# A change to a kernel

A Trainium2 kernel in raw Bass. Each change is traced through the code before it is run; then its result is given, and at the end why.

## The inputs

The reference program's inputs, by name, type and shape:

~~~text
x: float32 [128, 128, 128]
adj: float32 [128, 128]
L0_gnn_W1: float32 [256, 128]
L0_gnn_b1: float32 [256]
L0_gnn_g1: float32 [256]
L0_gnn_be1: float32 [256]
L0_gnn_W2: float32 [128, 256]
L0_gnn_b2: float32 [128]
L0_gnn_g2: float32 [128]
L0_gnn_be2: float32 [128]
L1_gnn_Wg0: float32 [128, 128]
L1_gnn_bg0: float32 [128]
L1_gnn_Wg1: float32 [128, 128]
L1_gnn_bg1: float32 [128]
L1_gnn_Wih: float32 [4, 512, 128]
L1_gnn_Whh: float32 [4, 512, 128]
L1_gnn_bih: float32 [4, 512]
L1_gnn_bhh: float32 [4, 512]
~~~

## The kernel

This version passes the check below. Parts that the changes do not touch are left out, as marked.

~~~python
from collections import namedtuple
from contextlib import ExitStack
import concourse.bass as bass
from concourse import mybir
F32 = mybir.dt.float32
F16 = mybir.dt.float16
ALU = mybir.AluOpType
ACT = mybir.ActivationFunctionType
P = 128
B = 128
HID = 256
HALVES = HID // P
COLS = B * P
CB = 4
CH = CB * P
CHUNKS = B // CB
UNROLL = 4
GB = 16
GC = GB * P
GCH = GB // CB
GROUPS = B // GB
EPS = 1e-5
WS = 64.0
HS = 256.0
MAX_SKIP = 4
WSL = MAX_SKIP * 4 * P // CHUNKS
GATE = {"i": 0, "f": 1, "g": 2, "o": 3}
BANK = {"i": 0, "g": 1, "f": 2, "o": 3}
Unit = namedtuple("Unit", "thread p s c b0 nb nw n k gate0")
def lstm_units(thread, plan):
    units, gate0 = [], 0
# ... lines 32 to 36 left out
X_UNITS, X_GATES = lstm_units("x", [(1, 1, j, CB * j, CB) for j in range(GCH)]
                              + [(2, 1, c, 8 * c, 8) for c in range(2)]
                              + [(2, 2, c, 8 * c, 8) for c in range(2)])
Y_UNITS, Y_GATES = lstm_units("y", [(3, s, c, 8 * c, 8) for s in (1, 2, 3) for c in range(2)]
                              + [(4, s, 0, 0, GB) for s in (1, 2, 3, 4)])
NX, NY = len(X_UNITS), len(Y_UNITS)
def unit(p, s, c=0):
    return next(u for u in X_UNITS + Y_UNITS if (u.p, u.s, u.c) == (p, s, c))
def gates(u):
    return "igo" if u.s == 1 else "figo"
def gate_no(u, q):
    return u.gate0 + gates(u).index(q) + 1
ORDER = [("norm1", 0), ("norm1", 1), ("norm1", 2), ("norm1", 3), unit(3, 1, 0), ("pair", 0), ("pair", 1),
         unit(3, 1, 1), ("pair", 2), ("pair", 3), unit(3, 2, 0), ("agg1", 0), ("agg1", 1), unit(3, 2, 1), ("agg1", 2), ("agg1", 3),
         ("lin1", 0), ("lin1", 1), unit(3, 3, 0), ("lin1", 2), ("lin1", 3), ("lin2", 0), ("lin2", 1),
         unit(3, 3, 1), ("lin2", 2), ("lin2", 3), ("agg2", 0), ("agg2", 1), ("agg2", 2), ("agg2", 3),
         unit(4, 1), unit(1, 1, 0), unit(1, 1, 1), unit(4, 2), unit(1, 1, 2), unit(1, 1, 3),
         unit(2, 1, 0), unit(4, 3), unit(2, 1, 1), unit(2, 2, 0), unit(4, 4), unit(2, 2, 1),
         ("norm2", 0), ("norm2", 1), ("norm2", 2), ("norm2", 3),
         ("store", 0), ("store", 1), ("store", 2), ("store", 3)]
def thread_of(item):
    return item.thread if isinstance(item, Unit) else "y" if item[0] in ("norm2", "store") else "x"
def gnn_kernel(nc, xn, adj, adjT, W1T, W2T, vec1, vec2, Wg0, Wg1, bg0, bg1, WihT, WhhT, bih, bhh,
               consts, out):
    ctx = ExitStack()
    with ctx:
        def sb(name, shape, dt=F32):
            return ctx.enter_context(nc.sbuf_tensor(name, shape, dt))
        def sem(name):
            return ctx.enter_context(nc.semaphore(name))
        z = sb("z", [P, HALVES, COLS])
        late = z[:, 1, :]
        def carve(at, n, dt=F32):
            return late[:, at:at + n] if dt is F32 else late[:, at:at + n].bitcast(dt)
        x1 = carve(0, 2 * GC).rearrange("p (t c) -> p t c", t=2)
        opA = carve(4096, GC, F16).rearrange("p (l c) -> p l c", l=2)
        opB = carve(6144, GC, F16).rearrange("p (l c) -> p l c", l=2)
        H = carve(8192, 2 * GC, F16).rearrange("p (t l c) -> p t l c", t=2, l=2)
        xin = carve(12288, GCH * CH).rearrange("p (j c) -> p j c", j=GCH)
        yT = carve(14336, GCH * CH).rearrange("p (j c) -> p j c", j=GCH)
        gbuf = {t: sb(f"gbuf_{t}", [P, 2, 4, CH]) for t in "xy"}
        cell = {t: sb(f"cell_{t}", [P, 2, CH]) for t in "xy"}
        hst = {t: sb(f"hst_{t}", [P, 2, 2, CH], F16) for t in "xy"}
        wst = gbuf["x"][:, :, :, :].rearrange("p a q c -> p (a q c)").rearrange("p (m c) -> p m c", m=2)
        W = sb("W", [P, 2, 2, MAX_SKIP * 4 * P], F16)
        xa = gbuf["y"][:, :, :, :].rearrange("p a q c -> p (a q) c")
        x_ring, agg = xa[:, 0:4, :], xa[:, 4:6, :]
        w1 = sb("w1", [P, HID])
        w2 = sb("w2", [P, HALVES, P])
        v1 = sb("v1", [P, 3, HALVES])
        v2 = sb("v2", [P, 3])
        cst = sb("cst", [P, P + 8])
        ident = cst[:, 0:P]
        adj_n = sb("adj_n", [P, P])
        adj_t = sb("adj_t", [P, P])
        wg = sb("wg", [P, 2, P])
        bgr = sb("bgr", [P, 2, P])
        bi = sb("bi", [P, 2, MAX_SKIP * 4])
        gbias = sb("gbias", [P, MAX_SKIP * 4])
        ahat = sb("ahat", [P, P])
        adjh = sb("adjh", [P, 2, P], F16)
        wgh = sb("wgh", [P, 2, 2, P], F16)
        idh = sb("idh", [P, P], F16)
        bias1_w = sb("bias1_w", [P, P], F16)
        bias1_x = sb("bias1_x", [P, CB, P], F16)
        bias2_w = sb("bias2_w", [P, P], F16)
        bias2_x = sb("bias2_x", [P, CB, P], F16)
        early = cell["x"][:, :, :].rearrange("p a (q c) -> p (a q) c", c=P)
        tmp, ones, zero = early[:, 0:4, :], early[:, 4, :], early[:, 5, :]
        tmph = sb("tmph", [P, 2, P], F16)
        minus_half = sb("minus_half", [P, CB])
        sm = sb("sm", [P, 6])
        mark = sb("mark", [P, GCH + 2])
        stats1 = sb("stats1", [P, HALVES, CHUNKS, 6])
        stats2 = stats1[:, 0, :, :]
        mv1 = sb("mv1", [P, HALVES, 2])
        mv2 = sb("mv2", [P, 1, 2])
        bn1 = sb("bn1", [P, 4, HALVES])
        bn2 = sb("bn2", [P, 4, 1])
        lst = {t: sb(f"lst_{t}", [P, GCH, CB, 6]) for t in "xy"}
        lmv = {t: sb(f"lmv_{t}", [P, GCH, 5, CB]) for t in "xy"}
        lrs = {t: sb(f"lrs_{t}", [P, GCH, CB]) for t in "xy"}
        ps = ctx.enter_context(nc.psum_tensor("ps", [P, 8, CH], F32))
        bank0 = {"x": 0, "y": 4}
        ld_adj, ld_w1, ld_misc, ld_lstm = sem("ld_adj"), sem("ld_w1"), sem("ld_misc"), sem("ld_lstm")
        ld_x = [sem(f"ld_x{i}") for i in range(UNROLL)]
        ld_xin = [sem(f"ld_xin{i}") for i in range(GCH)]
        pre_d, pre_a, pre_p, pre_t = sem("pre_d"), sem("pre_a"), sem("pre_p"), sem("pre_t")
# ... lines 125 to 127 left out
        bn1_d, bn1_p = sem("bn1_d"), sem("bn1_p")
        r_act, o_mm, o_cp, o_st = sem("r_act"), sem("o_mm"), sem("o_cp"), sem("o_st")
        bn2_d, bn2_p = sem("bn2_d"), sem("bn2_p")
        yT_a, tr_t, y_d, st_d, mv_d, rs_p, x1_d, x1h_a, x1l_p = (
            sem(n) for n in ("yT_a", "tr_t", "y_d", "st_d", "mv_d", "rs_p", "x1_d", "x1h_a", "x1l_p"))
        agg1_t, lin1_t, lin2_t, agg2_t = (sem(n) for n in ("agg1_t", "lin1_t", "lin2_t", "agg2_t"))
        vh_a, rh_a, sh_a, h0h_a = (sem(n) for n in ("vh_a", "rh_a", "sh_a", "h0h_a"))
        vl_d, rl_d, sl_d, h0l_d = (sem(n) for n in ("vl_d", "rl_d", "sl_d", "h0l_d"))
        fin_t, y2_d, st2_d, mv2_d, rs2_p, o_d = (
            sem(n) for n in ("fin_t", "y2_d", "st2_d", "mv2_d", "rs2_p", "o_d"))
        stored = [sem(f"stored{j}") for j in range(GCH)]
        g_t = {t: sem(f"g_t_{t}") for t in "xy"}
        g_a = {t: sem(f"g_a_{t}") for t in "xy"}
        ig_d = {t: sem(f"ig_d_{t}") for t in "xy"}
        fc_p = {t: sem(f"fc_p_{t}") for t in "xy"}
        c_d = {t: sem(f"c_d_{t}") for t in "xy"}
        tc_a = {t: sem(f"tc_a_{t}") for t in "xy"}
        h_d = {t: sem(f"h_d_{t}") for t in "xy"}
        hi_d = {t: sem(f"hi_d_{t}") for t in "xy"}
        lo_p = {t: sem(f"lo_p_{t}") for t in "xy"}
        UNITS = {"x": NX, "y": NY}
        NGATES = {"x": X_GATES, "y": Y_GATES}
        F_PER_GROUP = {"x": 2, "y": 7}
        def chunk_no(g, j):
            return g * GCH + (j + 1)
        def unit_no(g, u):
            return g * UNITS[u.thread] + (u.k + 1)
        def gate_count(g, u, q):
            return g * NGATES[u.thread] + gate_no(u, q)
        def f_no(g, u):
            units = X_UNITS if u.thread == "x" else Y_UNITS
            return g * F_PER_GROUP[u.thread] + sum(w.s > 1 for w in units[:u.k + 1])
        def before(u):
            return (X_UNITS if u.thread == "x" else Y_UNITS)[u.k - 1]
        def cols(j):
            return slice(j * CH, (j + 1) * CH)
# ... lines 164 to 168 left out
        def gate_buf(u, q):
            return gbuf[u.thread][:, u.k % 2, BANK[q], 0:u.n]
# ... lines 171 to 173 left out
            return folded(hst[u.thread][:, u.c, part, 0:u.n], u)
        block = ctx.enter_context(nc.Block())
        def turns(eng, body):
            body(0, None)
            with eng.Fori(1, GROUPS) as g:
                body(g, g - 1)
            body(None, GROUPS - 1)
        @block.sync
        def _(sp):
            for dst, src in ((adj_n[:], adj), (adj_t[:], adjT), (cst[:], consts)):
                sp.dma_start(dst, src).then_inc(ld_adj, 16)
            sp.dma_start(w1[:], W1T).then_inc(ld_w1, 16)
            for i in range(UNROLL):
                sp.dma_start(x_ring[:, i, :], xn[:, cols(i)]).then_inc(ld_x[i], 16)
            for dst, src in ((v1[:], vec1), (v2[:], vec2), (w2[:], W2T), (wg[:, 0, :], Wg0), (wg[:, 1, :], Wg1),
                             (bgr[:, 0, :], bg0), (bgr[:, 1, :], bg1), (bi[:, 0, :], bih), (bi[:, 1, :], bhh)):
                sp.dma_start(dst, src).then_inc(ld_misc, 16)
            sp.dma_start(wst[:, 0, :], WihT).then_inc(ld_lstm, 16)
# ... lines 192 to 196 left out
            sp.wait_ge(o_mm, CHUNKS)
            for j in range(GCH):
                sp.dma_start(xin[:, j, :], xn[:, cols(j)]).then_inc(ld_xin[j], 16)
            def stores(gy):
                for item in ORDER:
                    if isinstance(item, Unit):
                        continue
                    kind, j = item
                    if kind == "store":
                        sp.wait_ge(o_d, gy * GCH + (GCH + j + 1))
                        sp.dma_start(out[:, bass.ds(gy * GC + j * CH, CH)], x1[:, gy % 2, cols(j)]).then_inc(stored[j], 16)
            def prefetch(g):
                for j in range(GCH):
                    sp.wait_ge(x1_d, chunk_no(g, j))
                    sp.dma_start(xin[:, j, :], xn[:, bass.ds(g * GC + (GC + j * CH), CH)]).then_inc(ld_xin[j], 16)
            prefetch(0)
            with sp.Fori(1, GROUPS - 1) as g:
                prefetch(g)
                stores(g - 1)
            stores(GROUPS - 2)
            stores(GROUPS - 1)
            for j in range(GCH):
                sp.wait_ge(stored[j], 16 * (GROUPS + 1))
        @block.tensor
        def _(pe):
            def mm(o, w, m, start, stop):
                return pe.matmul(o, w, m, start=start, stop=stop, skip_group_check=True)
            pe.wait_ge(ld_adj, 48)
            pe.wait_ge(pre_p, 2)
            mm(ps[:, 1, 0:P], ones, adj_t[:], True, True).then_inc(pre_t, 1)
            pe.wait_ge(pre_d, 6)
            pe.transpose(ps[:, 0, 0:P], tmp[:, 1, :], ident).then_inc(pre_t, 1)
            pe.wait_ge(pre_d, 8)
            pe.wait_ge(ld_w1, 16)
            def aggregate(n, i):
                k = n * UNROLL + i
                pe.wait_ge(ld_x[i], n * 16 + 16)
                if not (isinstance(k, int) and k < 2):
                    pe.wait_ge(agg_cp, k - 1)
                for b in range(CB):
                    last = mm(ps[:, i % 2, b * P:(b + 1) * P], x_ring[:, i, b * P:(b + 1) * P], ahat[:], True, True)
                last.then_inc(agg_mm, 1)
            def hidden(n, i):
                k = n * UNROLL + i
# ... lines 241 to 246 left out
            def turn_a(n):
                aggregate(n, 0)
                for i in range(1, UNROLL):
                    aggregate(n, i)
                    hidden(n, i - 1)
                hidden(n, UNROLL - 1)
# ... lines 253 to 316 left out
                    if n == 0:
                        pe.wait_ge(lo_p[t], unit_no(g, unit(u.p, u.s - 1, u.c)))
                    mm(o, w[0], h[1], False, True).then_inc(g_t[t], 1)
            def turn_c(gx, gy):
                for item in ORDER:
                    g = gx if thread_of(item) == "x" else gy
                    if g is None:
                        continue
                    if isinstance(item, Unit):
                        lstm(g, item)
                        continue
                    kind, j = item
                    o = ps[:, j, :]
                    if kind == "norm1":
                        if not isinstance(g, int):
                            pe.wait_ge(g_a["x"], g * X_GATES)
                        pe.wait_ge(yT_a, chunk_no(g, j))
                        for b in range(CB):
                            last = pe.transpose(o[:, b * P:(b + 1) * P], yT[:, j, b * P:(b + 1) * P], ident)
                        last.then_inc(tr_t, 1)
                    elif kind == "agg1":
                        pe.wait_ge(x1h_a, chunk_no(g, j))
# ... lines 339 to 345 left out
                        mm(o, wgh[:, 0, 0, :], opB[:, 1, cols(j)], False, True).then_inc(lin1_t, 1)
                    elif kind == "lin2":
                        pe.wait_ge(rl_d, chunk_no(g, j))
                        mm(o, bias2_w[:], bias2_x[:, :, :].rearrange("p b c -> p (b c)"), True, False)
                        node_products(o, opA, wgh[:, 1, :, :], j, False).then_inc(lin2_t, 1)
                    elif kind == "agg2":
                        pe.wait_ge(sl_d, chunk_no(g, j))
# ... lines 353 to 364 left out
        def _(act):
            a = nc.scalar.activation
            act.wait_ge(ld_adj, 48)
            a(adjh[:, 0, :], adj_t[:], ACT.Copy, scale=WS).then_inc(pre_a, 1)
            act.wait_ge(ld_misc, 144)
            a(wgh[:, :, 0, :], wg[:], ACT.Copy, scale=WS).then_inc(pre_a, 1)
            a(idh[:], ident, ACT.Copy, scale=1.0 / HS).then_inc(pre_a, 1)
            def turn_a(n):
                for step in range(UNROLL + 1):
                    if step < UNROLL:
                        i = step
                        k = n * UNROLL + i
                        act.wait_ge(agg_mm, k + 1)
                        if not (isinstance(k, int) and k < 2):
                            act.wait_ge(z_mm, k - 1)
                        a(agg[:, i % 2, :], ps[:, i % 2, :], ACT.Copy).then_inc(agg_cp, 1)
                    if step:
                        i = step - 1
                        k = n * UNROLL + i
                        act.wait_ge(z_mm, k + 1)
                        a(z[:, :, bass.ds(n * (UNROLL * CH) + i * CH, CH)],
                          ps[:, 2 + 2 * (i % 2):4 + 2 * (i % 2), :], ACT.Copy).then_inc(z_cp, 1)
                        if isinstance(n, int) and step == 1:
                            act.wait_ge(ld_lstm, 32)
                        s = bass.ds(n * (UNROLL * WSL) + i * WSL, WSL)
                        a(W[:, :, 0, s], wst[:, :, s], ACT.Copy, scale=WS).then_inc(w_hi, 1)
# ... lines 391 to 401 left out
            def lstm(g, u):
                t = u.thread
                if u.k >= 2:
                    act.wait_ge(lo_p[t], g * UNITS[t] + (u.k - 1))
                scale = 1.0 / (WS * (WS if u.p == 1 else HS))
                for q in gates(u):
                    act.wait_ge(g_t[t], gate_count(g, u, q))
                    at = (u.p - 1) * 4 + GATE[q]
                    a(gate_buf(u, q), ps[:, bank0[t] + BANK[q], 0:u.n], ACT.Tanh if q == "g" else ACT.Sigmoid,
                      bias=gbias[:, at:at + 1], scale=scale).then_inc(g_a[t], 1)
                act.wait_ge(c_d[t], unit_no(g, u))
                a(gate_buf(u, "i"), cell[t][:, u.c % 2, 0:u.n], ACT.Tanh).then_inc(tc_a[t], 1)
            def turn_c(gx, gy):
                for item in ORDER:
                    g = gx if thread_of(item) == "x" else gy
                    if g is None:
                        continue
                    if isinstance(item, Unit):
                        lstm(g, item)
                        continue
                    kind, j = item
                    if kind == "norm1":
                        if not isinstance(g, int):
                            act.wait_ge(o_d, g * GCH - (GCH - 1) + j)
                        a(yT[:, j, :], z[:, 0, bass.ds(g * GC + j * CH, CH)], ACT.Identity,
                          bias=bn2[:, 3, 0:1], scale=bn2[:, 2, 0:1]).then_inc(yT_a, 1)
                    elif kind == "pair":
                        act.wait_ge(x1_d, chunk_no(g, j))
                        a(opA[:, 0, cols(j)], x1[:, g % 2, cols(j)], ACT.Copy).then_inc(x1h_a, 1)
                    elif kind == "agg1":
                        act.wait_ge(agg1_t, chunk_no(g, j))
                        a(opB[:, 0, cols(j)], ps[:, j, :], ACT.Copy, scale=1.0 / WS).then_inc(vh_a, 1)
# ... lines 434 to 444 left out
        def _(dve):
            v = nc.vector
            dve.wait_ge(ld_adj, 48)
            v.tensor_tensor(tmp[:, 0, :], adj_n[:], ident, ALU.add).then_inc(pre_d, 1)
            v.tensor_tensor(tmp[:, 2, :], adj_t[:], ident, ALU.add).then_inc(pre_d, 1)
            dve.wait_ge(pre_d, 2)
            v.reduce_sum(sm[:, 0:1], tmp[:, 0, :], mybir.AxisListType.X)
            v.reduce_sum(sm[:, 1:2], tmp[:, 2, :], mybir.AxisListType.X)
# ... lines 453 to 458 left out
            dve.wait_ge(pre_p, 3)
            v.tensor_scalar(tmp[:, 1, :], tmp[:, 0, :], sm[:, 5:6], None, ALU.mult).then_inc(pre_d, 1)
            dve.wait_ge(pre_t, 2)
            v.tensor_scalar(ahat[:], ps[:, 0, 0:P], sm[:, 5:6], None, ALU.mult).then_inc(pre_d, 1)
            def low(o, full, high, scale):
                return v.scalar_tensor_tensor(out=o, in0=full, scalar=scale, in1=high, op0=ALU.mult, op1=ALU.subtract)
            dve.wait_ge(pre_a, 1)
            low(adjh[:, 1, :], adj_t[:], adjh[:, 0, :], WS)
            pick = cst[:, P:P + 8]
            v.tensor_copy(tmp[:, 0, :], ps[:, 1, 0:P]).then_inc(pre_d, 1)
            dve.wait_ge(ld_misc, 144)
# ... lines 470 to 487 left out
            dve.wait_ge(pre_p, 3)
            v.tensor_scalar(bias2_w[:], zero, pick[:, 6:7], WS, ALU.add, ALU.mult)
            dve.wait_ge(pre_a, 2)
            low(wgh[:, :, 1, :], wg[:], wgh[:, :, 0, :], WS)
            def turn_a(n):
                for i in range(UNROLL):
                    dve.wait_ge(w_hi, n * UNROLL + (i + 1))
                    dve.wait_ge(z_cp, n * UNROLL + (i + 1))
                    s = bass.ds(n * (UNROLL * WSL) + i * WSL, WSL)
                    low(W[:, :, 1, s], wst[:, :, s], W[:, :, 0, s], WS).then_inc(w_lo, 1)
                    for h in range(HALVES):
                        last = v.bn_stats(stats1[:, h, bass.ds(n * UNROLL + i, 1), :].rearrange("p a s -> p (a s)"),
                                          z[:, h, bass.ds(n * (UNROLL * CH) + i * CH, CH)])
                    last.then_inc(z_st, 1)
# ... lines 502 to 529 left out
            batchnorm(o_cp, [stats2[:, :, :].rearrange("p k s -> p (k s)")], mv2, bn2,
                      (v2[:, 0:1], v2[:, 1:2], v2[:, 2:3]), bn2_d, bn2_p)
            v.memset(mark[:, GCH:GCH + 1], 0.0).then_inc(y2_d, GCH)
            v.memset(mark[:, GCH + 1:GCH + 2], 0.0).then_inc(o_d, GCH)
            def lstm(g, u):
                t = u.thread
                c = cell[t][:, u.c % 2, 0:u.n]
                dve.wait_ge(g_a[t], gate_count(g, u, "g"))
                if u.s == 1:
                    v.tensor_tensor(c, gate_buf(u, "i"), gate_buf(u, "g"), ALU.mult).then_inc(c_d[t], 1)
                else:
                    v.tensor_tensor(gate_buf(u, "g"), gate_buf(u, "i"), gate_buf(u, "g"), ALU.mult).then_inc(ig_d[t], 1)
                    dve.wait_ge(ig_d[t], f_no(g, u))
                    dve.wait_ge(fc_p[t], f_no(g, u))
                    v.tensor_tensor(c, gate_buf(u, "g"), gate_buf(u, "f"), ALU.add).then_inc(c_d[t], 1)
                dve.wait_ge(tc_a[t], unit_no(g, u))
                v.scalar_tensor_tensor(out=gate_buf(u, "g"), in0=gate_buf(u, "o"), scalar=HS, in1=gate_buf(u, "i"),
                                       op0=ALU.mult, op1=ALU.mult).then_inc(h_d[t], 1)
                dve.wait_ge(h_d[t], unit_no(g, u))
                v.tensor_copy(h_out(g, u, 0), folded(gate_buf(u, "g"), u)).then_inc(hi_d[t], 1)
            def norm_stats(t, g, y, j, y_s, y_done, st_s, mv_s):
                dve.wait_ge(y_s, y_done)
                for b in range(CB):
                    last = v.bn_stats(lst[t][:, j, b, :], y[:, b * P:(b + 1) * P])
                last.then_inc(st_s, 1)
                mean_e, m2_e, mean_o, m2_o = (lst[t][:, j, :, k] for k in (1, 2, 4, 5))
                mean, diff, m2, sq, ve = (lmv[t][:, j, k, :] for k in range(5))
                dve.wait_ge(st_s, chunk_no(g, j))
                v.tensor_tensor(diff, mean_e, mean_o, ALU.subtract)
                v.scalar_tensor_tensor(out=m2, in0=m2_e, scalar=P * EPS, in1=m2_o, op0=ALU.add,
                                       op1=ALU.add).then_inc(mv_s, 1)
                dve.wait_ge(mv_s, g * (3 * GCH) + (3 * j + 1))
                v.scalar_tensor_tensor(out=mean, in0=diff, scalar=-0.5, in1=mean_e, op0=ALU.mult, op1=ALU.add)
                v.scalar_tensor_tensor(out=sq, in0=diff, scalar=0.25, in1=diff, op0=ALU.mult,
                                       op1=ALU.mult).then_inc(mv_s, 1)
                dve.wait_ge(mv_s, g * (3 * GCH) + (3 * j + 2))
                v.scalar_tensor_tensor(out=ve, in0=m2, scalar=1.0 / P, in1=sq, op0=ALU.mult,
                                       op1=ALU.add).then_inc(mv_s, 1)
            def norm_apply(t, g, y, o, j, rs_s, o_s):
                dve.wait_ge(rs_s, chunk_no(g, j))
                for b in range(CB):
                    at = slice(b * P, (b + 1) * P)
                    last = v.tensor_scalar(o[:, at], y[:, at], lmv[t][:, j, 0, b:b + 1], lrs[t][:, j, b:b + 1],
                                           ALU.subtract, ALU.mult)
                last.then_inc(o_s, 1)
            def conv_low(g, j, high_s, o_s, o, scalar, op):
                dve.wait_ge(high_s, chunk_no(g, j))
                v.scalar_tensor_tensor(out=o[:, 1, cols(j)], in0=ps[:, j, :], scalar=scalar, in1=o[:, 0, cols(j)],
                                       op0=op, op1=ALU.subtract).then_inc(o_s, 1)
            def turn_c(gx, gy):
                for item in ORDER:
                    g = gx if thread_of(item) == "x" else gy
                    if g is None:
                        continue
                    if isinstance(item, Unit):
# ... lines 585 to 590 left out
                        y = xin[:, j, :]
                        v.tensor_tensor(y, ps[:, j, :], y, ALU.add).then_inc(y_d, 1)
                        norm_stats("x", g, y, j, y_d, chunk_no(g, j), st_d, mv_d)
                    elif kind == "pair":
                        if not isinstance(g, int):
                            dve.wait_ge(stored[j], g * 16)
                        norm_apply("x", g, xin[:, j, :], x1[:, g % 2, cols(j)], j, rs_p, x1_d)
                    elif kind == "agg1":
                        conv_low(g, j, vh_a, vl_d, opB, 1.0 / WS, ALU.mult)
                    elif kind == "lin1":
# ... lines 601 to 604 left out
                        conv_low(g, j, h0h_a, h0l_d, opA, 0.0, ALU.max)
                    elif kind == "norm2":
                        dve.wait_ge(fin_t, chunk_no(g, j))
                        y = yT[:, j, :]
                        v.tensor_tensor(y, ps[:, bank0["y"] + j, :], x1[:, g % 2, cols(j)], ALU.add).then_inc(y2_d, 1)
                        norm_stats("y", g, y, j, y2_d, g * GCH + (GCH + j + 1), st2_d, mv2_d)
                    elif kind == "store":
                        norm_apply("y", g, yT[:, j, :], x1[:, g % 2, cols(j)], j, rs2_p, o_d)
            turns(dve, turn_c)
        @block.gpsimd
        def _(pool):
# ... lines 616 to 626 left out
                gp.tensor_tensor(bn[:, 1, :], bn[:, 0, :], minus_half[:, 0:h], ALU.pow).then_inc(p, 1)
            def lstm(g, u):
                t = u.thread
                if u.s > 1:
                    pool.wait_ge(g_a[t], gate_count(g, u, "f"))
                    gp.tensor_tensor(gate_buf(u, "f"), gate_buf(u, "f"), cell[t][:, u.c % 2, 0:u.n],
                                     ALU.mult).then_inc(fc_p[t], 1)
                pool.wait_ge(hi_d[t], unit_no(g, u))
                gp.tensor_tensor(h_out(g, u, 1), folded(gate_buf(u, "g"), u), h_out(g, u, 0),
                                 ALU.subtract).then_inc(lo_p[t], 1)
            def rstd(t, g, j, mv_s, rs_s):
                pool.wait_ge(mv_s, g * (3 * GCH) + 3 * (j + 1))
                gp.tensor_tensor(lrs[t][:, j, :], lmv[t][:, j, 4, :], minus_half[:], ALU.pow).then_inc(rs_s, 1)
            def turn_c(gx, gy):
                for item in ORDER:
                    g = gx if thread_of(item) == "x" else gy
                    if g is None:
                        continue
                    if isinstance(item, Unit):
                        lstm(g, item)
                        continue
                    kind, j = item
                    if kind == "norm1":
                        rstd("x", g, j, mv_d, rs_p)
                    elif kind == "pair":
                        pool.wait_ge(x1h_a, chunk_no(g, j))
                        gp.tensor_tensor(opA[:, 1, cols(j)], x1[:, g % 2, cols(j)], opA[:, 0, cols(j)],
                                         ALU.subtract).then_inc(x1l_p, 1)
                    elif kind == "norm2":
                        rstd("y", g, j, mv2_d, rs2_p)
            turns(pool, turn_c)
def kernel(**inputs):
# ... lines 659 to 665 left out
    consts = _np.zeros((P, P + 8), _np.float32)
# ... lines 667 to 689 left out
    for name, v in host.items():
        v = _np.ascontiguousarray(v)
        arrays[f"in_{name}_dram"] = v
        args.append(nc.dram_tensor(f"in_{name}_dram", v.shape, _mybir.dt.from_np(v.dtype), kind="ExternalInput").ap())
    args.append(nc.dram_tensor("out_dram", (P, COLS), F32, kind="ExternalOutput").ap())
# ... lines 695 to 699 left out
~~~

## The check

Each version is built for the chip and then run in the instruction-level simulator with its race detector on. The run must end, and the outputs must be finite and agree with the reference within bounds. A version can fail by a data race, a semaphore race, a deadlock, NaN or inf, wrong values, a read of memory that it has not written, or a refusal by the build. The simulator fills memory that was never written with NaN and refuses most reads of bytes that still belong to an earlier tile. The race detector takes semaphore waits and drains, with what follows from them, as order. Queue order serves between TensorE's matmuls and transposes, except in the row-tile case below; on another engine it does not order a compute instruction's write after an earlier compute instruction's read, whatever the distance. It also counts as data races, when nothing orders them, two engines on one PSUM bank and 32-partition quadrant, reads included; two matmuls from different row tiles of one tiling mode into one bank and quadrant; and two Pool instructions in which different Q7 cores both read or both write the same 16 partitions, the cores being counted from each operand's start partition. A wait on an engine's compute instruction covers its earlier compute instructions. Most reads of SBUF or PSUM bytes last written under another tensor's name are refused, padding included.

## Change 1, to the kernel above

~~~diff
--- before.py
+++ after.py
@@ -46,16 +46,17 @@
     return "igo" if u.s == 1 else "figo"
 def gate_no(u, q):
     return u.gate0 + gates(u).index(q) + 1
-ORDER = [("norm1", 0), ("norm1", 1), ("norm1", 2), ("norm1", 3), unit(3, 1, 0), ("pair", 0), ("pair", 1),
-         unit(3, 1, 1), ("pair", 2), ("pair", 3), unit(3, 2, 0), ("agg1", 0), ("agg1", 1), unit(3, 2, 1), ("agg1", 2), ("agg1", 3),
-         ("lin1", 0), ("lin1", 1), unit(3, 3, 0), ("lin1", 2), ("lin1", 3), ("lin2", 0), ("lin2", 1),
-         unit(3, 3, 1), ("lin2", 2), ("lin2", 3), ("agg2", 0), ("agg2", 1), ("agg2", 2), ("agg2", 3),
-         unit(4, 1), unit(1, 1, 0), unit(1, 1, 1), unit(4, 2), unit(1, 1, 2), unit(1, 1, 3),
-         unit(2, 1, 0), unit(4, 3), unit(2, 1, 1), unit(2, 2, 0), unit(4, 4), unit(2, 2, 1),
-         ("norm2", 0), ("norm2", 1), ("norm2", 2), ("norm2", 3),
-         ("store", 0), ("store", 1), ("store", 2), ("store", 3)]
+ORDER = [unit(3, 1, 0), unit(3, 1, 1), ("agg1", 0), ("agg1", 1), unit(3, 2, 0), ("agg1", 2), ("agg1", 3),
+         unit(3, 2, 1), ("lin1", 0), ("lin1", 1), unit(3, 3, 0), ("norm1", 0), ("lin1", 2), ("lin1", 3),
+         ("norm1", 1), unit(3, 3, 1), ("lin2", 0), ("apply1", 0), ("lin2", 1), ("norm1", 2), unit(4, 1), ("apply1", 1),
+         ("norm1", 3), unit(4, 2), ("lin2", 2), ("lin2", 3), ("apply1", 2), ("agg2", 0), ("agg2", 1),
+         ("apply1", 3), ("agg2", 2), ("agg2", 3), unit(4, 3), unit(1, 1, 0), unit(1, 1, 1), unit(4, 4),
+         unit(1, 1, 2), unit(1, 1, 3), ("norm2", 0), unit(2, 1, 0), ("norm2", 1), ("pair", 0), unit(2, 1, 1),
+         ("store", 0), ("norm2", 2), ("pair", 1), unit(2, 2, 0), ("store", 1), ("norm2", 3), ("pair", 2),
+         unit(2, 2, 1), ("store", 2), ("pair", 3), ("store", 3)]
+THREAD = {"norm1": "w", "apply1": "w", "pair": "w", "norm2": "y", "store": "y"}
 def thread_of(item):
-    return item.thread if isinstance(item, Unit) else "y" if item[0] in ("norm2", "store") else "x"
+    return item.thread if isinstance(item, Unit) else THREAD.get(item[0], "x")
 def gnn_kernel(nc, xn, adj, adjT, W1T, W2T, vec1, vec2, Wg0, Wg1, bg0, bg1, WihT, WhhT, bih, bhh,
                consts, out):
     ctx = ExitStack()
@@ -68,12 +69,11 @@
         late = z[:, 1, :]
         def carve(at, n, dt=F32):
             return late[:, at:at + n] if dt is F32 else late[:, at:at + n].bitcast(dt)
-        x1 = carve(0, 2 * GC).rearrange("p (t c) -> p t c", t=2)
-        opA = carve(4096, GC, F16).rearrange("p (l c) -> p l c", l=2)
-        opB = carve(6144, GC, F16).rearrange("p (l c) -> p l c", l=2)
-        H = carve(8192, 2 * GC, F16).rearrange("p (t l c) -> p t l c", t=2, l=2)
-        xin = carve(12288, GCH * CH).rearrange("p (j c) -> p j c", j=GCH)
-        yT = carve(14336, GCH * CH).rearrange("p (j c) -> p j c", j=GCH)
+        x1 = carve(0, 3 * GC).rearrange("p (t c) -> p t c", t=3)
+        opA = carve(6144, GC, F16).rearrange("p (l c) -> p l c", l=2)
+        opB = carve(8192, GC, F16).rearrange("p (l c) -> p l c", l=2)
+        H = carve(10240, 2 * GC, F16).rearrange("p (t l c) -> p t l c", t=2, l=2)
+        xin = carve(14336, GCH * CH).rearrange("p (j c) -> p j c", j=GCH)
         gbuf = {t: sb(f"gbuf_{t}", [P, 2, 4, CH]) for t in "xy"}
         cell = {t: sb(f"cell_{t}", [P, 2, CH]) for t in "xy"}
         hst = {t: sb(f"hst_{t}", [P, 2, 2, CH], F16) for t in "xy"}
@@ -81,19 +81,19 @@
         W = sb("W", [P, 2, 2, MAX_SKIP * 4 * P], F16)
         xa = gbuf["y"][:, :, :, :].rearrange("p a q c -> p (a q) c")
         x_ring, agg = xa[:, 0:4, :], xa[:, 4:6, :]
-        w1 = sb("w1", [P, HID])
-        w2 = sb("w2", [P, HALVES, P])
+        early = cell["x"][:, :, :].rearrange("p a (q c) -> p (a q) c", c=P)
+        tmp, ones, zero = early[:, 0:4, :], early[:, 4, :], early[:, 5, :]
+        early = cell["y"][:, :, :].rearrange("p a (q c) -> p (a q) c", c=P)
+        adj_n, adj_t, wg, bgr = early[:, 0, :], early[:, 1, :], early[:, 2:4, :], early[:, 4:6, :]
+        ahat = early[:, 6, :]
+        early = hst["x"][:, :, :, :].rearrange("p a l c -> p (a l c)").bitcast(F32)
+        w1, w2 = early[:, 0:HID], early[:, HID:2 * HID].rearrange("p (h c) -> p h c", h=HALVES)
         v1 = sb("v1", [P, 3, HALVES])
         v2 = sb("v2", [P, 3])
         cst = sb("cst", [P, P + 8])
         ident = cst[:, 0:P]
-        adj_n = sb("adj_n", [P, P])
-        adj_t = sb("adj_t", [P, P])
-        wg = sb("wg", [P, 2, P])
-        bgr = sb("bgr", [P, 2, P])
         bi = sb("bi", [P, 2, MAX_SKIP * 4])
         gbias = sb("gbias", [P, MAX_SKIP * 4])
-        ahat = sb("ahat", [P, P])
         adjh = sb("adjh", [P, 2, P], F16)
         wgh = sb("wgh", [P, 2, 2, P], F16)
         idh = sb("idh", [P, P], F16)
@@ -101,13 +101,12 @@
         bias1_x = sb("bias1_x", [P, CB, P], F16)
         bias2_w = sb("bias2_w", [P, P], F16)
         bias2_x = sb("bias2_x", [P, CB, P], F16)
-        early = cell["x"][:, :, :].rearrange("p a (q c) -> p (a q) c", c=P)
-        tmp, ones, zero = early[:, 0:4, :], early[:, 4, :], early[:, 5, :]
         tmph = sb("tmph", [P, 2, P], F16)
         minus_half = sb("minus_half", [P, CB])
         sm = sb("sm", [P, 6])
-        mark = sb("mark", [P, GCH + 2])
-        stats1 = sb("stats1", [P, HALVES, CHUNKS, 6])
+        mark = sb("mark", [P, GCH + 1])
+        early = hst["y"][:, :, :, :].rearrange("p a l c -> p (a l c)").bitcast(F32)
+        stats1 = early[:, 0:HALVES * CHUNKS * 6].rearrange("p (h k s) -> p h k s", h=HALVES, k=CHUNKS)
         stats2 = stats1[:, 0, :, :]
         mv1 = sb("mv1", [P, HALVES, 2])
         mv2 = sb("mv2", [P, 1, 2])
@@ -116,6 +115,9 @@
         lst = {t: sb(f"lst_{t}", [P, GCH, CB, 6]) for t in "xy"}
         lmv = {t: sb(f"lmv_{t}", [P, GCH, 5, CB]) for t in "xy"}
         lrs = {t: sb(f"lrs_{t}", [P, GCH, CB]) for t in "xy"}
+        nmr = sb("nmr", [P, GCH, CB])
+        yT = sb("yT", [P, 2, CH])
+        y2 = sb("y2", [P, 2, CH])
         ps = ctx.enter_context(nc.psum_tensor("ps", [P, 8, CH], F32))
         bank0 = {"x": 0, "y": 4}
         ld_adj, ld_w1, ld_misc, ld_lstm = sem("ld_adj"), sem("ld_w1"), sem("ld_misc"), sem("ld_lstm")
@@ -128,8 +130,8 @@
         bn1_d, bn1_p = sem("bn1_d"), sem("bn1_p")
         r_act, o_mm, o_cp, o_st = sem("r_act"), sem("o_mm"), sem("o_cp"), sem("o_st")
         bn2_d, bn2_p = sem("bn2_d"), sem("bn2_p")
-        yT_a, tr_t, y_d, st_d, mv_d, rs_p, x1_d, x1h_a, x1l_p = (
-            sem(n) for n in ("yT_a", "tr_t", "y_d", "st_d", "mv_d", "rs_p", "x1_d", "x1h_a", "x1l_p"))
+        yT_a, tr_t, y_d, st_d, mv_d, rs_p, x1_a, x1h_a, x1l_p = (
+            sem(n) for n in ("yT_a", "tr_t", "y_d", "st_d", "mv_d", "rs_p", "x1_a", "x1h_a", "x1l_p"))
         agg1_t, lin1_t, lin2_t, agg2_t = (sem(n) for n in ("agg1_t", "lin1_t", "lin2_t", "agg2_t"))
         vh_a, rh_a, sh_a, h0h_a = (sem(n) for n in ("vh_a", "rh_a", "sh_a", "h0h_a"))
         vl_d, rl_d, sl_d, h0l_d = (sem(n) for n in ("vl_d", "rl_d", "sl_d", "h0l_d"))
@@ -140,6 +142,7 @@
         g_a = {t: sem(f"g_a_{t}") for t in "xy"}
         ig_d = {t: sem(f"ig_d_{t}") for t in "xy"}
         fc_p = {t: sem(f"fc_p_{t}") for t in "xy"}
+        c1_p = {t: sem(f"c1_p_{t}") for t in "xy"}
         c_d = {t: sem(f"c_d_{t}") for t in "xy"}
         tc_a = {t: sem(f"tc_a_{t}") for t in "xy"}
         h_d = {t: sem(f"h_d_{t}") for t in "xy"}
@@ -147,16 +150,19 @@
         lo_p = {t: sem(f"lo_p_{t}") for t in "xy"}
         UNITS = {"x": NX, "y": NY}
         NGATES = {"x": X_GATES, "y": Y_GATES}
-        F_PER_GROUP = {"x": 2, "y": 7}
         def chunk_no(g, j):
             return g * GCH + (j + 1)
         def unit_no(g, u):
             return g * UNITS[u.thread] + (u.k + 1)
         def gate_count(g, u, q):
             return g * NGATES[u.thread] + gate_no(u, q)
+        def step_no(g, u, first):
+            units = X_UNITS if u.thread == "x" else Y_UNITS
+            return g * sum((w.s == 1) == first for w in units) + sum((w.s == 1) == first for w in units[:u.k + 1])
+        def first_no(g, u):
+            return step_no(g, u, True)
         def f_no(g, u):
-            units = X_UNITS if u.thread == "x" else Y_UNITS
-            return g * F_PER_GROUP[u.thread] + sum(w.s > 1 for w in units[:u.k + 1])
+            return step_no(g, u, False)
         def before(u):
             return (X_UNITS if u.thread == "x" else Y_UNITS)[u.k - 1]
         def cols(j):
@@ -174,18 +180,20 @@
             return folded(hst[u.thread][:, u.c, part, 0:u.n], u)
         block = ctx.enter_context(nc.Block())
         def turns(eng, body):
-            body(0, None)
-            with eng.Fori(1, GROUPS) as g:
-                body(g, g - 1)
-            body(None, GROUPS - 1)
+            body(0, None, None)
+            body(1, 0, None)
+            with eng.Fori(1, GROUPS - 1) as g:
+                body(g + 1, g, g - 1)
+            body(None, GROUPS - 1, GROUPS - 2)
+            body(None, None, GROUPS - 1)
         @block.sync
         def _(sp):
-            for dst, src in ((adj_n[:], adj), (adj_t[:], adjT), (cst[:], consts)):
+            for dst, src in ((adj_n, adj), (adj_t, adjT), (cst[:], consts)):
                 sp.dma_start(dst, src).then_inc(ld_adj, 16)
-            sp.dma_start(w1[:], W1T).then_inc(ld_w1, 16)
+            sp.dma_start(w1, W1T).then_inc(ld_w1, 16)
             for i in range(UNROLL):
                 sp.dma_start(x_ring[:, i, :], xn[:, cols(i)]).then_inc(ld_x[i], 16)
-            for dst, src in ((v1[:], vec1), (v2[:], vec2), (w2[:], W2T), (wg[:, 0, :], Wg0), (wg[:, 1, :], Wg1),
+            for dst, src in ((v1[:], vec1), (v2[:], vec2), (w2, W2T), (wg[:, 0, :], Wg0), (wg[:, 1, :], Wg1),
                              (bgr[:, 0, :], bg0), (bgr[:, 1, :], bg1), (bi[:, 0, :], bih), (bi[:, 1, :], bhh)):
                 sp.dma_start(dst, src).then_inc(ld_misc, 16)
             sp.dma_start(wst[:, 0, :], WihT).then_inc(ld_lstm, 16)
@@ -197,24 +205,16 @@
             sp.wait_ge(o_mm, CHUNKS)
             for j in range(GCH):
                 sp.dma_start(xin[:, j, :], xn[:, cols(j)]).then_inc(ld_xin[j], 16)
-            def stores(gy):
-                for item in ORDER:
-                    if isinstance(item, Unit):
-                        continue
-                    kind, j = item
-                    if kind == "store":
-                        sp.wait_ge(o_d, gy * GCH + (GCH + j + 1))
-                        sp.dma_start(out[:, bass.ds(gy * GC + j * CH, CH)], x1[:, gy % 2, cols(j)]).then_inc(stored[j], 16)
-            def prefetch(g):
-                for j in range(GCH):
-                    sp.wait_ge(x1_d, chunk_no(g, j))
-                    sp.dma_start(xin[:, j, :], xn[:, bass.ds(g * GC + (GC + j * CH), CH)]).then_inc(ld_xin[j], 16)
-            prefetch(0)
-            with sp.Fori(1, GROUPS - 1) as g:
-                prefetch(g)
-                stores(g - 1)
-            stores(GROUPS - 2)
-            stores(GROUPS - 1)
+            def turn_c(gw, gx, gy):
+                if gw is not None and not (isinstance(gw, int) and gw == 0):
+                    for j in range(GCH):
+                        sp.wait_ge(x1_a, gw * GCH - (GCH - 1) + j)
+                        sp.dma_start(xin[:, j, :], xn[:, bass.ds(gw * GC + j * CH, CH)]).then_inc(ld_xin[j], 16)
+                for kind, j in (item for item in ORDER if not isinstance(item, Unit)):
+                    if kind == "store" and gy is not None:
+                        sp.wait_ge(o_d, chunk_no(gy, j))
+                        sp.dma_start(out[:, bass.ds(gy * GC + j * CH, CH)], x1[:, gy % 3, cols(j)]).then_inc(stored[j], 16)
+            turns(sp, turn_c)
             for j in range(GCH):
                 sp.wait_ge(stored[j], 16 * (GROUPS + 1))
         @block.tensor
@@ -223,7 +223,7 @@
                 return pe.matmul(o, w, m, start=start, stop=stop, skip_group_check=True)
             pe.wait_ge(ld_adj, 48)
             pe.wait_ge(pre_p, 2)
-            mm(ps[:, 1, 0:P], ones, adj_t[:], True, True).then_inc(pre_t, 1)
+            mm(ps[:, 1, 0:P], ones, adj_t, True, True).then_inc(pre_t, 1)
             pe.wait_ge(pre_d, 6)
             pe.transpose(ps[:, 0, 0:P], tmp[:, 1, :], ident).then_inc(pre_t, 1)
             pe.wait_ge(pre_d, 8)
@@ -234,7 +234,7 @@
                 if not (isinstance(k, int) and k < 2):
                     pe.wait_ge(agg_cp, k - 1)
                 for b in range(CB):
-                    last = mm(ps[:, i % 2, b * P:(b + 1) * P], x_ring[:, i, b * P:(b + 1) * P], ahat[:], True, True)
+                    last = mm(ps[:, i % 2, b * P:(b + 1) * P], x_ring[:, i, b * P:(b + 1) * P], ahat, True, True)
                 last.then_inc(agg_mm, 1)
             def hidden(n, i):
                 k = n * UNROLL + i
@@ -317,9 +317,9 @@
                     if n == 0:
                         pe.wait_ge(lo_p[t], unit_no(g, unit(u.p, u.s - 1, u.c)))
                     mm(o, w[0], h[1], False, True).then_inc(g_t[t], 1)
-            def turn_c(gx, gy):
+            def turn_c(gw, gx, gy):
                 for item in ORDER:
-                    g = gx if thread_of(item) == "x" else gy
+                    g = {"w": gw, "x": gx, "y": gy}[thread_of(item)]
                     if g is None:
                         continue
                     if isinstance(item, Unit):
@@ -328,11 +328,11 @@
                     kind, j = item
                     o = ps[:, j, :]
                     if kind == "norm1":
-                        if not isinstance(g, int):
-                            pe.wait_ge(g_a["x"], g * X_GATES)
+                        if gx is not None:
+                            pe.wait_ge(rl_d, chunk_no(gx, j))
                         pe.wait_ge(yT_a, chunk_no(g, j))
                         for b in range(CB):
-                            last = pe.transpose(o[:, b * P:(b + 1) * P], yT[:, j, b * P:(b + 1) * P], ident)
+                            last = pe.transpose(o[:, b * P:(b + 1) * P], yT[:, j % 2, b * P:(b + 1) * P], ident)
                         last.then_inc(tr_t, 1)
                     elif kind == "agg1":
                         pe.wait_ge(x1h_a, chunk_no(g, j))
@@ -346,6 +346,8 @@
                         mm(o, wgh[:, 0, 0, :], opB[:, 1, cols(j)], False, True).then_inc(lin1_t, 1)
                     elif kind == "lin2":
                         pe.wait_ge(rl_d, chunk_no(g, j))
+                        if gw is not None:
+                            pe.wait_ge(y_d, chunk_no(gw, j))
                         mm(o, bias2_w[:], bias2_x[:, :, :].rearrange("p b c -> p (b c)"), True, False)
                         node_products(o, opA, wgh[:, 1, :, :], j, False).then_inc(lin2_t, 1)
                     elif kind == "agg2":
@@ -365,9 +367,9 @@
         def _(act):
             a = nc.scalar.activation
             act.wait_ge(ld_adj, 48)
-            a(adjh[:, 0, :], adj_t[:], ACT.Copy, scale=WS).then_inc(pre_a, 1)
+            a(adjh[:, 0, :], adj_t, ACT.Copy, scale=WS).then_inc(pre_a, 1)
             act.wait_ge(ld_misc, 144)
-            a(wgh[:, :, 0, :], wg[:], ACT.Copy, scale=WS).then_inc(pre_a, 1)
+            a(wgh[:, :, 0, :], wg, ACT.Copy, scale=WS).then_inc(pre_a, 1)
             a(idh[:], ident, ACT.Copy, scale=1.0 / HS).then_inc(pre_a, 1)
             def turn_a(n):
                 for step in range(UNROLL + 1):
@@ -409,11 +411,16 @@
                     at = (u.p - 1) * 4 + GATE[q]
                     a(gate_buf(u, q), ps[:, bank0[t] + BANK[q], 0:u.n], ACT.Tanh if q == "g" else ACT.Sigmoid,
                       bias=gbias[:, at:at + 1], scale=scale).then_inc(g_a[t], 1)
-                act.wait_ge(c_d[t], unit_no(g, u))
+                if u.s == 1:
+                    act.wait_ge(c1_p[t], first_no(g, u))
+                else:
+                    act.wait_ge(c_d[t], f_no(g, u))
                 a(gate_buf(u, "i"), cell[t][:, u.c % 2, 0:u.n], ACT.Tanh).then_inc(tc_a[t], 1)
-            def turn_c(gx, gy):
+            def turn_c(gw, gx, gy):
                 for item in ORDER:
-                    g = gx if thread_of(item) == "x" else gy
+                    if item == unit(2, 1, 0) and gw is not None:
+                        act.wait_ge(x1_a, chunk_no(gw, GCH - 1))
+                    g = {"w": gw, "x": gx, "y": gy}[thread_of(item)]
                     if g is None:
                         continue
                     if isinstance(item, Unit):
@@ -421,13 +428,21 @@
                         continue
                     kind, j = item
                     if kind == "norm1":
-                        if not isinstance(g, int):
-                            act.wait_ge(o_d, g * GCH - (GCH - 1) + j)
-                        a(yT[:, j, :], z[:, 0, bass.ds(g * GC + j * CH, CH)], ACT.Identity,
+                        if not (isinstance(g, int) and g == 0 and j < 2):
+                            act.wait_ge(tr_t, g * GCH + (j - 1))
+                        a(yT[:, j % 2, :], z[:, 0, bass.ds(g * GC + j * CH, CH)], ACT.Identity,
                           bias=bn2[:, 3, 0:1], scale=bn2[:, 2, 0:1]).then_inc(yT_a, 1)
+                    elif kind == "apply1":
+                        act.wait_ge(rs_p, g * (2 * GCH) + 2 * (j + 1))
+                        if not (isinstance(g, int) and g < 3):
+                            act.wait_ge(stored[j], g * 16 - 16)
+                        for b in range(CB):
+                            at = slice(b * P, (b + 1) * P)
+                            last = a(x1[:, g % 3, j * CH + b * P:j * CH + (b + 1) * P], xin[:, j, at], ACT.Identity,
+                                     bias=nmr[:, j, b:b + 1], scale=lrs["x"][:, j, b:b + 1])
+                        last.then_inc(x1_a, 1)
                     elif kind == "pair":
-                        act.wait_ge(x1_d, chunk_no(g, j))
-                        a(opA[:, 0, cols(j)], x1[:, g % 2, cols(j)], ACT.Copy).then_inc(x1h_a, 1)
+                        a(opA[:, 0, cols(j)], x1[:, g % 3, cols(j)], ACT.Copy).then_inc(x1h_a, 1)
                     elif kind == "agg1":
                         act.wait_ge(agg1_t, chunk_no(g, j))
                         a(opB[:, 0, cols(j)], ps[:, j, :], ACT.Copy, scale=1.0 / WS).then_inc(vh_a, 1)
@@ -445,8 +460,8 @@
         def _(dve):
             v = nc.vector
             dve.wait_ge(ld_adj, 48)
-            v.tensor_tensor(tmp[:, 0, :], adj_n[:], ident, ALU.add).then_inc(pre_d, 1)
-            v.tensor_tensor(tmp[:, 2, :], adj_t[:], ident, ALU.add).then_inc(pre_d, 1)
+            v.tensor_tensor(tmp[:, 0, :], adj_n, ident, ALU.add).then_inc(pre_d, 1)
+            v.tensor_tensor(tmp[:, 2, :], adj_t, ident, ALU.add).then_inc(pre_d, 1)
             dve.wait_ge(pre_d, 2)
             v.reduce_sum(sm[:, 0:1], tmp[:, 0, :], mybir.AxisListType.X)
             v.reduce_sum(sm[:, 1:2], tmp[:, 2, :], mybir.AxisListType.X)
@@ -459,11 +474,11 @@
             dve.wait_ge(pre_p, 3)
             v.tensor_scalar(tmp[:, 1, :], tmp[:, 0, :], sm[:, 5:6], None, ALU.mult).then_inc(pre_d, 1)
             dve.wait_ge(pre_t, 2)
-            v.tensor_scalar(ahat[:], ps[:, 0, 0:P], sm[:, 5:6], None, ALU.mult).then_inc(pre_d, 1)
+            v.tensor_scalar(ahat, ps[:, 0, 0:P], sm[:, 5:6], None, ALU.mult).then_inc(pre_d, 1)
             def low(o, full, high, scale):
                 return v.scalar_tensor_tensor(out=o, in0=full, scalar=scale, in1=high, op0=ALU.mult, op1=ALU.subtract)
             dve.wait_ge(pre_a, 1)
-            low(adjh[:, 1, :], adj_t[:], adjh[:, 0, :], WS)
+            low(adjh[:, 1, :], adj_t, adjh[:, 0, :], WS)
             pick = cst[:, P:P + 8]
             v.tensor_copy(tmp[:, 0, :], ps[:, 1, 0:P]).then_inc(pre_d, 1)
             dve.wait_ge(ld_misc, 144)
@@ -488,7 +503,7 @@
             dve.wait_ge(pre_p, 3)
             v.tensor_scalar(bias2_w[:], zero, pick[:, 6:7], WS, ALU.add, ALU.mult)
             dve.wait_ge(pre_a, 2)
-            low(wgh[:, :, 1, :], wg[:], wgh[:, :, 0, :], WS)
+            low(wgh[:, :, 1, :], wg, wgh[:, :, 0, :], WS)
             def turn_a(n):
                 for i in range(UNROLL):
                     dve.wait_ge(w_hi, n * UNROLL + (i + 1))
@@ -530,14 +545,11 @@
             batchnorm(o_cp, [stats2[:, :, :].rearrange("p k s -> p (k s)")], mv2, bn2,
                       (v2[:, 0:1], v2[:, 1:2], v2[:, 2:3]), bn2_d, bn2_p)
             v.memset(mark[:, GCH:GCH + 1], 0.0).then_inc(y2_d, GCH)
-            v.memset(mark[:, GCH + 1:GCH + 2], 0.0).then_inc(o_d, GCH)
             def lstm(g, u):
                 t = u.thread
                 c = cell[t][:, u.c % 2, 0:u.n]
-                dve.wait_ge(g_a[t], gate_count(g, u, "g"))
-                if u.s == 1:
-                    v.tensor_tensor(c, gate_buf(u, "i"), gate_buf(u, "g"), ALU.mult).then_inc(c_d[t], 1)
-                else:
+                if u.s > 1:
+                    dve.wait_ge(g_a[t], gate_count(g, u, "g"))
                     v.tensor_tensor(gate_buf(u, "g"), gate_buf(u, "i"), gate_buf(u, "g"), ALU.mult).then_inc(ig_d[t], 1)
                     dve.wait_ge(ig_d[t], f_no(g, u))
                     dve.wait_ge(fc_p[t], f_no(g, u))
@@ -559,7 +571,8 @@
                 v.scalar_tensor_tensor(out=m2, in0=m2_e, scalar=P * EPS, in1=m2_o, op0=ALU.add,
                                        op1=ALU.add).then_inc(mv_s, 1)
                 dve.wait_ge(mv_s, g * (3 * GCH) + (3 * j + 1))
-                v.scalar_tensor_tensor(out=mean, in0=diff, scalar=-0.5, in1=mean_e, op0=ALU.mult, op1=ALU.add)
+                v.scalar_tensor_tensor(out=mean, in0=diff, scalar=-0.5 if t == "y" else 0.5, in1=mean_e, op0=ALU.mult,
+                                       op1=ALU.add if t == "y" else ALU.subtract)
                 v.scalar_tensor_tensor(out=sq, in0=diff, scalar=0.25, in1=diff, op0=ALU.mult,
                                        op1=ALU.mult).then_inc(mv_s, 1)
                 dve.wait_ge(mv_s, g * (3 * GCH) + (3 * j + 2))
@@ -576,9 +589,9 @@
                 dve.wait_ge(high_s, chunk_no(g, j))
                 v.scalar_tensor_tensor(out=o[:, 1, cols(j)], in0=ps[:, j, :], scalar=scalar, in1=o[:, 0, cols(j)],
                                        op0=op, op1=ALU.subtract).then_inc(o_s, 1)
-            def turn_c(gx, gy):
+            def turn_c(gw, gx, gy):
                 for item in ORDER:
-                    g = gx if thread_of(item) == "x" else gy
+                    g = {"w": gw, "x": gx, "y": gy}[thread_of(item)]
                     if g is None:
                         continue
                     if isinstance(item, Unit):
@@ -591,10 +604,6 @@
                         y = xin[:, j, :]
                         v.tensor_tensor(y, ps[:, j, :], y, ALU.add).then_inc(y_d, 1)
                         norm_stats("x", g, y, j, y_d, chunk_no(g, j), st_d, mv_d)
-                    elif kind == "pair":
-                        if not isinstance(g, int):
-                            dve.wait_ge(stored[j], g * 16)
-                        norm_apply("x", g, xin[:, j, :], x1[:, g % 2, cols(j)], j, rs_p, x1_d)
                     elif kind == "agg1":
                         conv_low(g, j, vh_a, vl_d, opB, 1.0 / WS, ALU.mult)
                     elif kind == "lin1":
@@ -605,11 +614,13 @@
                         conv_low(g, j, h0h_a, h0l_d, opA, 0.0, ALU.max)
                     elif kind == "norm2":
                         dve.wait_ge(fin_t, chunk_no(g, j))
-                        y = yT[:, j, :]
-                        v.tensor_tensor(y, ps[:, bank0["y"] + j, :], x1[:, g % 2, cols(j)], ALU.add).then_inc(y2_d, 1)
+                        if j >= 2:
+                            dve.wait_ge(o_d, chunk_no(g, j - 2))
+                        y = y2[:, j % 2, :]
+                        v.tensor_tensor(y, ps[:, bank0["y"] + j, :], x1[:, g % 3, cols(j)], ALU.add).then_inc(y2_d, 1)
                         norm_stats("y", g, y, j, y2_d, g * GCH + (GCH + j + 1), st2_d, mv2_d)
                     elif kind == "store":
-                        norm_apply("y", g, yT[:, j, :], x1[:, g % 2, cols(j)], j, rs2_p, o_d)
+                        norm_apply("y", g, y2[:, j % 2, :], x1[:, g % 3, cols(j)], j, rs2_p, o_d)
             turns(dve, turn_c)
         @block.gpsimd
         def _(pool):
@@ -627,7 +638,11 @@
                 gp.tensor_tensor(bn[:, 1, :], bn[:, 0, :], minus_half[:, 0:h], ALU.pow).then_inc(p, 1)
             def lstm(g, u):
                 t = u.thread
-                if u.s > 1:
+                if u.s == 1:
+                    pool.wait_ge(g_a[t], gate_count(g, u, "g"))
+                    gp.tensor_tensor(cell[t][:, u.c % 2, 0:u.n], gate_buf(u, "i"), gate_buf(u, "g"),
+                                     ALU.mult).then_inc(c1_p[t], 1)
+                else:
                     pool.wait_ge(g_a[t], gate_count(g, u, "f"))
                     gp.tensor_tensor(gate_buf(u, "f"), gate_buf(u, "f"), cell[t][:, u.c % 2, 0:u.n],
                                      ALU.mult).then_inc(fc_p[t], 1)
@@ -637,9 +652,12 @@
             def rstd(t, g, j, mv_s, rs_s):
                 pool.wait_ge(mv_s, g * (3 * GCH) + 3 * (j + 1))
                 gp.tensor_tensor(lrs[t][:, j, :], lmv[t][:, j, 4, :], minus_half[:], ALU.pow).then_inc(rs_s, 1)
-            def turn_c(gx, gy):
+                if t == "x":
+                    pool.wait_ge(rs_s, g * (2 * GCH) + (2 * j + 1))
+                    gp.tensor_tensor(nmr[:, j, :], lmv[t][:, j, 0, :], lrs[t][:, j, :], ALU.mult).then_inc(rs_s, 1)
+            def turn_c(gw, gx, gy):
                 for item in ORDER:
-                    g = gx if thread_of(item) == "x" else gy
+                    g = {"w": gw, "x": gx, "y": gy}[thread_of(item)]
                     if g is None:
                         continue
                     if isinstance(item, Unit):
@@ -650,7 +668,7 @@
                         rstd("x", g, j, mv_d, rs_p)
                     elif kind == "pair":
                         pool.wait_ge(x1h_a, chunk_no(g, j))
-                        gp.tensor_tensor(opA[:, 1, cols(j)], x1[:, g % 2, cols(j)], opA[:, 0, cols(j)],
+                        gp.tensor_tensor(opA[:, 1, cols(j)], x1[:, g % 3, cols(j)], opA[:, 0, cols(j)],
                                          ALU.subtract).then_inc(x1l_p, 1)
                     elif kind == "norm2":
                         rstd("y", g, j, mv2_d, rs2_p)
~~~

### Trace

1. Hunks in order.
 - ORDER and THREAD: a third thread "w" (norm1, apply1, pair) runs one group ahead of x and two ahead of y.
 - Carve: x1 gets three slots; opA, opB, H and xin move; yT leaves `late`.
 - Aliases: adj_n, adj_t, wg, bgr, ahat in cell_y; w1, w2 in hst_x; stats1 in hst_y; mark shrinks.
 - New: nmr, yT and y2 (two slots each), c1_p; x1_d becomes x1_a; step_no, first_no, f_no.
 - turns, sync stores and prefetch: three arguments, slot `% 3`.
 - PE: norm1 waits rl_d instead of g_a; lin2 waits y_d.
 - ACT: c1_p/c_d waits, x1_a wait, yT ring, apply1.
 - DVE: o_d memset gone, first-step product gone, sign of mean, y2.
 - Pool: first-step product, nmr.

2. Carve. x1 0–6144, opA 6144–8192, opB 8192–10240, H 10240–14336, xin 14336–16384. COLS is 16384, so the regions are disjoint and end exactly at the edge.

3. Space, bytes per partition.
 - z 131072, gbuf 32768, cell 8192, hst 8192, W 16384: 196608.
 - Constants and small operands (v1 to minus_half): 5652. sm 24, mark 20, mv and bn 72, lst 768, lmv 640, lrs 128, nmr 64: 7368 running. yT and y2 add 8192: 15560.
 - Total 212168. The Trainium skill (SBUF) puts usable space near 208 KiB = 212992. That leaves several hundred bytes; padding small tensors to 32 bytes costs about 120. It fits.

4. Aliases. cell_y has eight 128-column blocks and seven are used. w1 and w2 use 512 of hst_x's 1024 F32 columns; stats1 uses 2·32·6 = 384 of hst_y's. Could a cell or hst write overtake a preamble read? The first cell_y write is Pool's at gy=0, in the loop's first trip. cell_x and hst_x are first written by units at gx=0. Both follow batchnorm's o_cp wait, hence PE, ACT and DVE preamble work. The names resolve to the same underlying tensors.

5. turns. GROUPS = 8: (0,-,-), (1,0,-), g=1..6 giving (2,1,0)…(7,6,5), then (-,7,6), (-,-,7). Every group passes each thread once. The loop index becomes `(g+1) % 3`; how the builder lowers modulo 3 is not shown.

6. x1 slots. apply1 at group g overwrites slot g%3, last stored by group g-3. The old wait `stored[j] >= g*16` for reuse distance 2, with the final wait `16 * (GROUPS + 1)`, shows a 16 offset set before. For distance 3 the need is 16(g-2)+16 = 16g-16, as written. At gw=2 it asks 16, the offset; at gw=3, 32, which is store 0; at gw=7, 96, stores 0–4. Could a partial increment of store g-2 meet it? That DMA needs o_d(g-2), made late in the same turn after y units whose ACT gates follow apply1 in ACT's queue. So the later DMA is not yet issued.

7. x path of norm. DVE gives 0.5·diff − mean_e = −mean; Pool forms nmr = −mean·rstd after waiting its own first rs_p (8g+2j+1); ACT waits 8g+2(j+1) and computes xin·rstd + nmr, which is right. Re-use of nmr, lrs and lmv: xin reloads only after x1_a(g-1,j) (`gw*GCH-(GCH-1)+j`: gw=1, j=0 gives 1), and norm1 needs that load. The DVE wait on ld_xin is left out, though it must exist for the earlier version's data.

8. ACT reads x1 in pair after writing it itself. `if item == unit(2, 1, 0) and gw is not None` waits x1_a for chunk 3, and all pairs come after that item while all apply1 come before. It runs ahead of the `g is None` skip, so turn 0 has it too.

9. yT ring: chunk n=4g+j needs transpose n-2, i.e. tr_t ≥ 4g+j-1. g=0 j=2 asks 1; g=1 j=0 asks 3. Exact.

10. PSUM banks 0–3. Bank 0 sequence: agg1, lin1, norm1 (waits rl_d, whose DVE read follows rh_a, so ACT's read is covered), DVE add (y_d), then lin2 waits y_d. In ORDER norm1 j precedes lin2 j for each j; bank 3: lin1 3, norm1 3, lin2 3. With gx None only turn 0 runs norm1, and yT_a there follows bn2.

11. The removed `pe.wait_ge(g_a["x"], ...)`: what stops agg1 0 from writing bank 0 while ACT still reads the gates of unit(2,2,1)? x1h_a for pair 0 comes before that unit on ACT, so it does not serve. PE's program first meets unit(3,1,0) and unit(3,1,1), whose input is the previous turn's path-2 output for the same group. That needs lo_p["x"] of those units, which follows hi_d, tc_a and hence every gate read. The exact wait is in the left-out windows/lstm lines; H's read-after-write already demanded it. In turn 1 no earlier x unit exists.

12. First step on Pool. `gates` "igo": waiting for g covers i. Cell re-use: unit(1,1,2) writes slot 0 after Pool already waited hi_d of unit(1,1,0), behind ACT's tanh read. Pool's read of i and g precedes ACT's write of i (c1_p) and DVE's write of g (tc_a). DVE no longer waits for gates, but tc_a comes after gate o on ACT. Counts: first_no 6 per group for x and 3 for y; f_no 2 and 7, the old constants. c_d now rises only for s>1, and ACT waits f_no. Pool's later read of its own cell write is behind hi_d.

13. gbuf for k<2 has no lo_p wait on ACT. For x, pair 3's x1l_p follows unit(2,2,1) on Pool, and agg1 consumes the pairs before unit(1,1,0). For y, the previous norm2 on PE needed unit(4,4)'s low part. Both reach ACT through g_t.

14. y2 ring. norm2 2 waits o_d(g,0) and norm2 3 waits o_d(g,1), each after the store in ORDER. norm2 0 of the next group overwrites y2[0], read by store 2 on the same engine, and queue order does not count. In between, DVE runs unit(3,1,0) and waits `h_d`, its own later instruction, which covers earlier ones. The same wait covers lst_y, lmv_y and y2[1].

15. o_d without the memset: sync asks chunk_no(gy,j), DVE chunk_no(g,j-2); the old ACT wait is gone. The y2_d memset stays, and norm2 still adds GCH. No other printed o_d wait remains.

16. opA: pair(gw) writes after units (1,1,j), whose g_t ACT already consumed; Pool follows x1h_a. Deadlock: every engine walks ORDER, and each printed wait points to the same or an earlier item; sync's prefetch in turn T waits on turn T-1.

17. Weighing: no printed line fails. The riskiest new access is agg1's write to banks 0–3 without the g_a wait, closed by the order behind unit(3,1,1) and its H dependence; next come the small margin in bytes and the modulo 3. The forecast is a pass.

Verdict before the run: it passes the check (chance of passing: 77 in 100).

### Result

The version passed the check.

## Why change 1 passed

A near version failed with a data race:

~~~text
RaceCondition: Single-core race (core 0)
WRITE(y2) without proper synchronization with prior op READ(y2) which is DVE instruction #450, but this WRITE is only synchronized with DVE instructions through #448.
Prior Instruction I-5120 : DVE TensorScalarPtr wait:S[rs2_p]>=R[DVE_tmp_5043] out=[dt.float32@z_set:R[DVE_tmp_5055][[32768, 128], [1, 128]]] in=[dt.float32@y2_set:[[1024, 128], [1, 128]], dt.float32@lmv_y_set:[[80, 128], [1, 1]], dt.float32@lrs_y_set:[[16, 128], [1, 1]]] op0=AluOpType.subtract reverse0=False op1=AluOpType.mult reverse1=False apply_transpose=False is_tensor_scalar_addr=False is_scalar_tensor_tensor=False is_tensor_tensor_scan=False negate_second_output=False 
[cut]
~~~

From that version to this one:

~~~diff
--- before.py
+++ after.py
@@ -615,4 +615,6 @@
                     elif kind == "norm2":
                         dve.wait_ge(fin_t, chunk_no(g, j))
+                        if j >= 2:
+                            dve.wait_ge(o_d, chunk_no(g, j - 2))
                         y = y2[:, j % 2, :]
                         v.tensor_tensor(y, ps[:, bank0["y"] + j, :], x1[:, g % 3, cols(j)], ALU.add).then_inc(y2_d, 1)
~~~

The easiest place to break was the shrunken y2 ring. `y = y2[:, j % 2, :]` gives norm2 2 the slot of norm2 0, and norm2 3 the slot of norm2 1. In ORDER, `("store", 0)` is DVE's last work before `("norm2", 2)`, and `("store", 1)` its last before `("norm2", 3)`. So the add that writes y2 comes directly behind the four `tensor_scalar` reads of the same slot.

The deciding rule is the check's: off TensorE, queue order does not order a write after an earlier read. `fin_t` comes from TensorE and covers none of those reads. `if j >= 2:` with `dve.wait_ge(o_d, chunk_no(g, j - 2))` does, since o_d rises on the store's last block.

The near version lacks exactly those two lines. Its message reports a WRITE(y2) against a READ(y2) by an instruction with `wait:S[rs2_p]`, op0 subtract and output in z, which is the store's `norm_apply`. It was DVE #450, with the write synchronized only through #448. The writer is not named. The read's operands print no offset, so the pair is likely store 0's first block and norm2 2's add. For j of 0 and 1 the next group is covered by the `h_d` waits of the y units in between.

On a chip. No chip run of this version is shown, and a pass in the simulator leaves that open.

The trace in hindsight. The forecast was right, and step 14 decided it: it named both o_d waits, gave the rule that queue order does not count, and closed the wrap to the next group through `h_d`. Step 17 ranked other accesses as riskier, yet the near run broke at step 14's place.



Several closings rested on left-out lines: step 4 on batchnorm, step 7 on the ld_xin wait, step 10 on the lin1 code, step 11 on lstm and windows, step 13 on PE's waits for low parts, and step 6 on the first 16 of `stored`. The result settles these for the simulator, together with the fit of 212168 bytes and the lowering of modulo 3.

To carry over. When a buffer shrinks to a two-slot ring whose reader and next writer share the Vector engine, check that each rewrite waits on a semaphore raised by the last read of that slot, or by a later compute instruction of that engine, as `h_d` is here, or that an explicit drain stands between. A wait on another engine's result that does not itself follow that read, or queue position, does not serve in this check.
